# A change to a kernel

A Trainium2 kernel in Tile for eight cores. Each change is traced through the code before it is run; then its result is given, and at the end why.

## The inputs

From the reference program:

~~~python
kernel_name = 'mk_macaron_d1_jaxref_r8_aba1bb'
~~~

The reference program's inputs, by name, type and shape, before any split over the cores:

~~~text
L0_attn_x: bfloat16 [16, 256, 128]
L0_attn_w_q: bfloat16 [16, 128, 64]
L0_attn_w_k: bfloat16 [16, 128, 64]
L0_attn_w_v: bfloat16 [16, 128, 64]
L0_attn_w_o: bfloat16 [1024, 128]
L0_ffn_gate_weight: bfloat16 [8, 128]
L0_ffn_ln_gamma: bfloat16 [128]
L0_ffn_ln_beta: bfloat16 [128]
L0_ffn_wi: bfloat16 [8, 128, 512]
L0_ffn_wo: bfloat16 [8, 512, 128]
L0_ffn_conf_w1: bfloat16 [64, 128]
L0_ffn_conf_b1: bfloat16 [64]
L0_ffn_conf_w2: bfloat16 [1, 64]
L0_ffn_conf_b2: bfloat16 [1]
L0_ffn_comp_w: bfloat16 [1, 128]
L0_ffn_comp_b: bfloat16 [1]
~~~

## The kernel

This version passes the check below.

~~~python
import concourse.bass as bass
import concourse.tile as tile
from concourse import mybir
from concourse.libnrt import get_dma_mask_from_physical, logical_to_physical_core_id
from concourse.masks import make_identity
F32 = mybir.dt.float32
BF = mybir.dt.bfloat16
F16 = mybir.dt.float16
ALU = mybir.AluOpType
ACTF = mybir.ActivationFunctionType
AX = mybir.AxisListType
EPS = 1e-5
NE = 8
CAP = 256
NSLOT = 1024
LIM = 128
RLO, RHI = 1e-30, 1e30
I32 = mybir.dt.int32
ALL = [list(range(8))]
def input_shard_spec():
    return {"L0_attn_x": (("core_a", "core_b", "hbm"), None, None)}
def kernel(tc, ins, outs):
    nc = tc.nc
    ins = {k: v[tuple(slice(None) for _ in v.shape)] for k, v in ins.items()}
    outs = [o[tuple(slice(None) for _ in o.shape)] for o in outs]
    V, S, T, G = nc.vector, nc.scalar, nc.tensor, nc.gpsimd
    with (
        tc.sbuf_pool(name="cst", bufs=1) as cst,
        tc.sbuf_pool(name="wk", bufs=1) as wk,
        tc.sbuf_pool(name="rot", bufs=2) as rot,
        tc.psum_pool(name="pa", bufs=2) as pa,
        tc.psum_pool(name="pb", bufs=4) as pb,
        tc.manual_schedule(engines={mybir.EngineType.PE, mybir.EngineType.Activation, mybir.EngineType.DVE}),
    ):
        def psA(dtype=F32, w=1024):
            return pa.tile([128, w], dtype, name="psA", tag="psA")
        def psB(dtype=F32, w=512):
            return pb.tile([128, w], dtype, name="psB", tag="psB")
        X = wk.tile([128, 4, 128], BF, name="X")
        gw = cst.tile([10, 128], BF, name="gw")
        nc.sync.dma_start(out=X[:].rearrange("p (b r) h -> p b r h", b=2),
                          in_=ins["L0_attn_x"].rearrange("b (p r) h -> p b r h", r=2))
        nc.scalar.dma_start(out=gw[0:8, :], in_=ins["L0_ffn_gate_weight"])
        nc.scalar.dma_start(out=gw[8:9, :], in_=ins["L0_ffn_ln_gamma"].rearrange("(o h) -> o h", o=1))
        nc.sync.dma_start(out=gw[9:10, :], in_=ins["L0_ffn_ln_beta"].rearrange("(o h) -> o h", o=1))
        WI = cst.tile([128, NE, 512], BF, name="WI")
        WO = cst.tile([128, NE, 4, 128], BF, name="WO")
        nc.sync.dma_start(out=WI[:], in_=ins["L0_ffn_wi"].rearrange("e h i -> h e i"))
        nc.sync.dma_start(out=WO[:], in_=ins["L0_ffn_wo"].rearrange("e (p c) h -> p e c h", c=4))
        WQ = cst.tile([128, 16, 64], BF, name="WQ")
        WK = cst.tile([128, 16, 64], BF, name="WK")
        WV = cst.tile([128, 16, 64], BF, name="WV")
        WP = cst.tile([128, 8, 128], BF, name="WP")
        WIv = WI[:].rearrange("h e (i c) -> h e i c", c=4)
        S.preload_act_table_set("natural_log_exp_and_others")
        ones = cst.tile([128, 512], BF, name="ones")
        V.memset(ones[:], 1.0)
        eps1 = cst.tile([128, 1], F32, name="eps1")
        V.memset(eps1[:], EPS)
        eps2 = cst.tile([128, 1], F32, name="eps2")
        V.memset(eps2[:], EPS * EPS)
        pid = V.partition_id()
        idb = cst.tile([128, 128], BF, name="idb")
        make_identity(nc, idb[:])
        tie = cst.tile([128, NE], F32, name="tie")
        G.iota(tie[:], pattern=[[1, NE]], base=0, channel_multiplier=0, allow_small_or_imprecise_dtypes=True)
        us = cst.tile([128, 128], BF, name="us")
        G.affine_select(out=us[:], in_=ones[:, 0:128], pattern=[[1, 128]], compare_op=ALU.is_gt, fill=0.0,
                        base=0, channel_multiplier=-1)
        ui = cst.tile([128, 128], BF, name="ui")
        G.affine_select(out=ui[:], in_=ones[:, 0:128], pattern=[[1, 128]], compare_op=ALU.is_ge, fill=0.0,
                        base=0, channel_multiplier=-1)
        class Moe:
            pass
        def warm(n, w=512):
            p = psB()
            for _ in range(n):
                T.matmul(p[:, 0:w], ones[:, 0:128], ones[:, 0:w], start=True, stop=True)
        def m_new(x, nm):
            M = Moe()
            M.x, M.nm = x, nm
            for f in ("st", "mv", "r", "nb", "xn", "xnT", "mx", "oh", "d", "rk", "slot", "base", "gk", "pl", "pr", "cnt", "rx", "pd"):
                setattr(M, f, {})
            return M
        def tl(M, f, b, shape, dt=F32):
            if b in getattr(M, f):
                return getattr(M, f)[b]
            t = wk.tile(shape, dt, name=f"{M.nm}{f}{b}")
            getattr(M, f)[b] = t
            return t
        def m_stat(M, b, i):
            if i == 0:
                tl(M, "st", b, [128, 2, 6])
                tl(M, "mv", b, [128, 2, 2])
            V.bn_stats(out=M.st[b][:, i, :], in_=M.x[b][:, i, :])
            if i == 1:
                for k in range(2):
                    V.bn_aggr(out=M.mv[b][:, k, :], in_=M.st[b][:, k, :])
        def m_rs(M, b, two=True):
            a = wk.tile([128, 2], F32, name=f"{M.nm}a{b}")
            if two:
                S.activation(a[:], M.mv[b][:, :, 1], ACTF.Ln, scale=1.0 + EPS, bias=eps2[:])
            else:
                S.activation(a[:], M.mv[b][:, :, 1], ACTF.Ln, bias=eps1[:])
            S.activation(tl(M, "rx", b, [128, 2])[:], a[:], ACTF.Exp, scale=-0.5)
            if not two:
                M.r[b] = M.rx[b]
        def m_r1(M, b):
            a = wk.tile([128, 2], F32, name=f"{M.nm}a1{b}")
            S.activation(a[:], M.mv[b][:, :, 1], ACTF.Ln, bias=eps1[:])
            S.activation(tl(M, "r", b, [128, 2])[:], a[:], ACTF.Exp, scale=-0.5)
        def m_xn(M, b, engines):
            r, mv = M.rx[b], M.mv[b]
            xn = tl(M, "xn", b, [128, 2, 128], BF)
            if "S" in engines:
                nb = tl(M, "nb", b, [128, 2])
                V.scalar_tensor_tensor(out=nb[:], in0=mv[:, :, 0], scalar=-1.0, in1=r[:], op0=ALU.mult,
                                       op1=ALU.mult)
            for i in range(2):
                if engines[i] == "S":
                    S.activation(xn[:, i, :], M.x[b][:, i, :], ACTF.Identity, scale=r[:, i:i + 1],
                                 bias=nb[:, i:i + 1])
                else:
                    (V if engines[i] == "V" else G).tensor_scalar(
                        out=xn[:, i, :], in0=M.x[b][:, i, :], scalar1=mv[:, i, 0:1], scalar2=r[:, i:i + 1],
                        op0=ALU.subtract, op1=ALU.mult)
        def m_tr(M, b):
            pt = psB(BF, 1024)
            for i in range(2):
                T.transpose(pt[:, i * 128:(i + 1) * 128], M.xn[b][:, i, :], idb[:])
            xnT = tl(M, "xnT", b, [128, 256], BF)
            V.tensor_copy(xnT[:], pt[:, 0:256])
        def mm(o, l, rr, st=False, last=False):
            T.matmul(o, l, rr, start=st, stop=last, skip_group_check=True)
        def m_logit(M, b):
            pl = M.pl[b] = psB()
            for i, g in enumerate((bh, bl)):
                mm(pl[:, 0:16], ones[:, 0:128], g[:].rearrange("p j e -> p (j e)"), st=i == 0)
            for i in range(2):
                for g in (gh, gl):
                    mm(pl[:, 8 * i:8 * i + 8], M.xnT[b][:, i * 128:(i + 1) * 128], g[:], last=g is gl)
        def b8(t2):
            return t2.unsqueeze(2).to_broadcast([128, 2, 8])
        def be(t8):
            return t8.unsqueeze(1).to_broadcast([128, 2, 8])
        def m_top(M, b):
            L = M.pl[b][:, 0:16].rearrange("p (j e) -> p j e", j=2)
            mx = tl(M, "mx", b, [128, 2])
            V.tensor_reduce(out=mx[:], in_=L, axis=AX.X, op=ALU.max)
            oh = tl(M, "oh", b, [128, 2, 8], BF)
            V.tensor_tensor(out=oh[:], in0=L, in1=b8(mx[:]), op=ALU.is_ge)
            d = tl(M, "d", b, [128, 2, 8])
            V.tensor_tensor(out=d[:], in0=L, in1=b8(mx[:]), op=ALU.subtract)
        def m_rank(M, b):
            pr = M.pr[b] = psB()
            oh = M.oh[b]
            f = oh[:].rearrange("p j e -> p (j e)")
            if b == 1:
                for q in range(2):
                    mm(pr[:, 0:16].rearrange("p (j e) -> p j e", j=2), ones[:, 0:128], be(M.oh[0][:, q, :]), st=q == 0)
            mm(pr[:, 0:16], us[:], f, st=b == 0)
            mm(pr[:, 0:8], us[:], oh[:, 1, :])
            mm(pr[:, 8:16], ui[:], oh[:, 0, :], last=True)
            if b == 1:
                pc = psB()
                for q in range(4):
                    mm(pc[:, 0:8], ones[:, 0:128], M.oh[q // 2][:, q % 2, :], st=q == 0, last=q == 3)
                S.copy(tl(M, "cnt", 0, [128, 8])[:], pc[:, 0:8])
        def m_slot(M, b):
            prv = M.pr[b][:, 0:16].rearrange("p (j e) -> p j e", j=2)
            ok = wk.tile([128, 2, 8], F32, name=f"{M.nm}ok{b}")
            V.scalar_tensor_tensor(out=ok[:], in0=prv, scalar=float(LIM), in1=M.oh[b][:], op0=ALU.is_lt, op1=ALU.mult)
            sl = wk.tile([128, 2, 8], F32, name=f"{M.nm}sl{b}")
            V.tensor_tensor(out=sl[:], in0=prv, in1=be(ebase[:]), op=ALU.add)
            V.tensor_tensor(out=sl[:], in0=sl[:], in1=ok[:], op=ALU.mult)
            slot = tl(M, "slot", b, [128, 2])
            V.tensor_reduce(out=slot[:], in_=sl[:], axis=AX.X, op=ALU.add)
            rk = tl(M, "rk", b, [128, 2, 8])
            V.tensor_copy(rk[:], prv)
        def m_base(M, b):
            hr = wk.tile([128, 2, 2], F32, name=f"{M.nm}hr{b}")
            G.tensor_scalar(out=hr[:, 0, :], in0=M.r[b][:, 0:2], scalar1=0.5, scalar2=1.0, op0=ALU.mult, op1=ALU.add)
            G.tensor_tensor(out=hr[:, 1, :], in0=M.mv[b][:, :, 0], in1=M.r[b][:, 0:2], op=ALU.mult)
            G.tensor_scalar(out=hr[:, 1, :], in0=hr[:, 1, :], scalar1=-0.5, scalar2=None, op0=ALU.mult)
            base = tl(M, "base", b, [128, 2, 128])
            for i in range(2):
                G.tensor_scalar(out=base[:, i, :], in0=M.x[b][:, i, :], scalar1=hr[:, 0, i:i + 1],
                                scalar2=hr[:, 1, i:i + 1], op0=ALU.mult, op1=ALU.add)
        def m_dsel(M, hf, j):
            V.tensor_scalar(out=M.D[:, hf, j, :], in0=iota[:, hf * 512:(hf + 1) * 512],
                            scalar1=M.slot[j // 2][:, j % 2:j % 2 + 1], scalar2=None, op0=ALU.is_equal)
        def m_disp(M, hf, j):
            if j == 0:
                M.pd[hf] = psB()
            T.matmul(M.pd[hf][:], M.xn[j // 2][:, j % 2, :], M.D[:, hf, j, :], start=j == 0, stop=j == 3)
        def second(M):
            r2 = wk.tile([128, 4, 8], F32, name="o_r2", tag="o_r2")
            for b in range(2):
                rb = r2[:, 2 * b:2 * b + 2, :]
                V.tensor_scalar(out=rb, in0=M.rk[b][:], scalar1=float(LIM - 1), scalar2=0.0, op0=ALU.subtract,
                                op1=ALU.max)
                V.tensor_tensor(out=rb, in0=rb, in1=M.oh[b][:], op=ALU.mult)
            with tc.For_i(0, NE, 1) as e:
                s2 = wk.tile([128, 4], F32, name="o_s2", tag="o_s2")
                V.tensor_copy(s2[:], r2[:, :, bass.ds(e, 1)].rearrange("p j o -> p (j o)"))
                D2 = wk.tile([128, 4, 128], BF, name="o_D2", tag="o_D2")
                p2 = psB()
                c2 = psB(BF, 1024)
                for j in range(4):
                    V.tensor_scalar(out=D2[:, j, :], in0=iota[:, 0:128], scalar1=s2[:, j:j + 1], scalar2=None,
                                    op0=ALU.is_equal)
                    T.matmul(p2[:, 0:128], M.xn[j // 2][:, j % 2, :], D2[:, j, :], start=j == 0, stop=j == 3)
                for j in range(4):
                    T.transpose(c2[:, j * 128:(j + 1) * 128], D2[:, j, :], idb[:])
                C2 = wk.tile([128, 512], BF, name="o_C2", tag="o_C2")
                V.tensor_copy(C2[:], c2[:, 0:512])
                X2 = wk.tile([128, 128], BF, name="o_X2", tag="o_X2")
                V.tensor_scalar(out=X2[:], in0=p2[:, 0:128], scalar1=gam, scalar2=bet, op0=ALU.mult, op1=ALU.add)
                wi2 = wk.tile([128, 512], BF, name="o_wi", tag="o_wi")
                V.tensor_copy(wi2[:], WI[:, bass.ds(e, 1), :].rearrange("h o i -> h (o i)"))
                wo2 = wk.tile([128, 4, 128], BF, name="o_wo", tag="o_wo")
                V.tensor_copy(wo2[:], WO[:, bass.ds(e, 1), :, :].rearrange("p o c h -> p (o c) h"))
                wi2v = wi2[:].rearrange("h (i c) -> h i c", c=4)
                h2 = psA()
                for c in range(4):
                    T.matmul(h2[:, c * 128:(c + 1) * 128], wi2v[:, :, c], X2[:], start=True, stop=True)
                H2 = wk.tile([128, 4, 128], BF, name="o_H2", tag="o_H2")
                S.activation(H2[:].rearrange("p c t -> p (c t)"), h2[:, 0:512], ACTF.Gelu)
                o2 = h2[:, 512:640]
                for c in range(4):
                    T.matmul(o2, H2[:, c, :], wo2[:, c, :], start=c == 0, stop=c == 3)
                e2 = wk.tile([128, 128], BF, name="o_e2", tag="o_e2")
                V.tensor_copy(e2[:], o2)
                q2 = psA()
                for j in range(4):
                    T.matmul(q2[:, j * 128:(j + 1) * 128], C2[:, j * 128:(j + 1) * 128], e2[:], start=True, stop=True)
                for j in range(4):
                    V.scalar_tensor_tensor(out=M.base[j // 2][:, j % 2, :], in0=q2[:, j * 128:(j + 1) * 128],
                                           scalar=M.gk[j // 2][:, j % 2:j % 2 + 1], in1=M.base[j // 2][:, j % 2, :], op0=ALU.mult, op1=ALU.add)
        def m_alloc(M):
            M.D = wk.tile([128, 2, 4, 512], BF, name="D", tag="D")
            M.XT = wk.tile([128, NSLOT], BF, name="XT", tag="XT")
            M.C = wk.tile([128, NE, 512], BF, name="C", tag="C")
        def m_main(M, emit, done, pre=None, last=False):
            nm = M.nm
            D, XT, C = M.D, M.XT, M.C
            cnt = M.cnt[0]
            every = wk.tile([128, 8, 8], F32, name=nm + "every")
            with tc.collective(replica_groups=ALL, shared_outs=[every[:]], sems=1) as cc:
                (rs,) = cc.sems
                cc.remote_dma_broadcast_einops(every[:], cnt[:], remote_sem=rs, repeat="R p e -> S p R e")
                cc.wait_inc(rs, 16, acquire=[every[:]])
            for b in range(2):
                S.activation(M.d[b][:], M.d[b][:], ACTF.Exp)
            S.preload_act_table(ACTF.Gelu)
            s16 = wk.tile([128, 4], F16, name=nm + "s16")
            for b in range(2):
                S.copy(s16[:, 2 * b:2 * b + 2], M.slot[b][:])
            phs, eos, pos = {}, {}, {}
            def ffn1(k):
                ph = phs[k] = psA()
                for a in range(2):
                    e = 2 * k + a
                    for c in range(4):
                        o = a * 512 + c * 128
                        T.matmul(ph[:, o:o + 128], WIv[:, e, :, c], XT[:, e * 128:(e + 1) * 128],
                                 start=True, stop=True)
            Hs = {}
            def gelu(k):
                H = Hs[k] = rot.tile([128, 2, 4, 128], BF, name="H", bufs=3)
                S.activation(H[:].rearrange("p a c t -> p (a c t)"), phs[k][:], ACTF.Gelu)
            def ffn2(k):
                po = pos[k] = psB()
                for a in range(2):
                    for c in range(4):
                        T.matmul(po[:, a * 128:(a + 1) * 128], Hs[k][:, a, c, :], WO[:, 2 * k + a, c, :],
                                 start=c == 0, stop=c == 3)
            def evac(k):
                eo = eos[k] = rot.tile([128, 256], BF, name="eo", bufs=3)
                V.tensor_copy(eo[:], pos[k][:, 0:256])
            def onehots(k):
                for e in (2 * k, 2 * k + 1):
                    V.tensor_scalar(out=C[:, e, :], in0=bc[:], scalar1=pidx[:, e:e + 1], scalar2=None, op0=ALU.is_equal)
            for hf in range(2):
                for j in range(4):
                    if (hf, j) not in done:
                        m_dsel(M, hf, j)
                for j in range(4):
                    if (hf, j) not in done:
                        m_disp(M, hf, j)
                if hf == 0:
                    S.activation(XT[:, 0:512], M.pd[0][:], ACTF.Identity, scale=gam, bias=bet)
            V.tensor_scalar(out=XT[:, 512:1024], in0=M.pd[1][:], scalar1=gam, scalar2=bet, op0=ALU.mult, op1=ALU.add)
            cm = wk.tile([128, 1], F32, name=nm + "cm")
            flag = wk.tile([128, 1], I32, name=nm + "flag")
            V.tensor_reduce(out=cm[:], in_=cnt[:], axis=AX.X, op=ALU.max)
            V.tensor_scalar(out=flag[:], in0=cm[:], scalar1=float(LIM), scalar2=None, op0=ALU.is_gt)
            ffn1(0)
            gelu(0)
            pbc = psB(F16, 1024)
            for j in range(4):
                T.transpose(pbc[:, j * 128:(j + 1) * 128], s16[:, j:j + 1].to_broadcast([128, 128]), id16[:])
            bc = wk.tile([128, 512], F16, name=nm + "bc")
            V.tensor_copy(bc[:], pbc[:, 0:512])
            if pre:
                pre()
            ffn1(1)
            gelu(1)
            onehots(0)
            more = nc.values_load(flag[0:1, 0:1], min_val=0, max_val=1)
            for b in range(2):
                if b not in M.base:
                    m_base(M, b)
            onehots(1)
            ffn1(2)
            gelu(2)
            ffn2(0)
            evac(0)
            onehots(2)
            pcs = [psB(), psB()]
            def comb(k):
                for j in range(4):
                    for a in range(2):
                        i = j % 2
                        T.matmul(pcs[j // 2][:, i * 128:(i + 1) * 128], C[:, 2 * k + a, j * 128:(j + 1) * 128],
                                 eos[k][:, a * 128:(a + 1) * 128], start=(k == 0 and a == 0 and i == 0),
                                 stop=(k == 3 and a == 1), skip_group_check=True)
            sm = wk.tile([128, 4], F32, name=nm + "sm")
            off = wk.tile([128, 8], F32, name=nm + "off")
            em = wk.tile([128, 8, 8], F32, name=nm + "em")
            wt = wk.tile([128, 4], F32, name=nm + "wt")
            grs = [wk.tile([128, 2, 8], F32, name=f"{nm}gr{b}") for b in range(2)]
            ffn1(3)
            gelu(3)
            ffn2(1)
            comb(0)
            evac(1)
            for b in range(2):
                V.tensor_reduce(out=sm[:, 2 * b:2 * b + 2], in_=M.d[b][:], axis=AX.X, op=ALU.add)
            V.tensor_tensor(out=em[:], in0=every[:].rearrange("p r e -> p e r"),
                            in1=mask[:].unsqueeze(1).to_broadcast([128, 8, 8]), op=ALU.mult)
            onehots(3)
            V.reciprocal(wt[:], sm[:])
            V.tensor_reduce(out=off[:], in_=em[:], axis=AX.X, op=ALU.add)
            ffn2(2)
            comb(1)
            evac(2)
            for b in range(2):
                V.tensor_tensor(out=grs[b][:], in0=M.rk[b][:], in1=be(off[:]), op=ALU.add)
            ffn2(3)
            comb(2)
            evac(3)
            for b in range(2):
                V.scalar_tensor_tensor(out=grs[b][:], in0=grs[b][:], scalar=float(CAP), in1=M.oh[b][:],
                                       op0=ALU.is_lt, op1=ALU.mult)
            for b in range(2):
                gk = tl(M, "gk", b, [128, 2])
                V.tensor_reduce(out=gk[:], in_=grs[b][:], axis=AX.X, op=ALU.add)
            for b in range(2):
                V.scalar_tensor_tensor(out=M.gk[b][:], in0=M.gk[b][:], scalar=0.5, in1=wt[:, 2 * b:2 * b + 2],
                                       op0=ALU.mult, op1=ALU.mult)
            comb(3)
            with tc.If(more > 0):
                second(M)
            if not last:
                S.preload_act_table_set("natural_log_exp_and_others")
            for b in range(2):
                for i in range(2):
                    emit(2 * b + i, pcs[b][:, i * 128:(i + 1) * 128], M.gk[b][:, i:i + 1], M.base[b][:, i, :])
        M1 = m_new([X[:, 0:2, :], X[:, 2:4, :]], "m1")
        for j in range(4):
            m_stat(M1, j // 2, j % 2)
        pgw = psB(BF, 1024)
        T.transpose(pgw[:, 0:10], gw[:], idb[0:10, 0:10])
        gate10 = cst.tile([128, 10], F32, name="gate10")
        S.copy(gate10[:], pgw[:, 0:10])
        gate, gam, bet = gate10[:, 0:8], gate10[:, 8:9], gate10[:, 9:10]
        gg = cst.tile([128, 8], F32, name="gg")
        G.tensor_scalar(out=gg[:], in0=gate, scalar1=gam, scalar2=None, op0=ALU.mult)
        gh = cst.tile([128, 8], BF, name="gh")
        gl = cst.tile([128, 8], BF, name="gl")
        G.tensor_copy(gh[:], gg[:])
        G.tensor_tensor(out=gl[:], in0=gg[:], in1=gh[:], op=ALU.subtract)
        bg = cst.tile([128, 8], F32, name="bg")
        G.tensor_scalar(out=bg[:], in0=gate, scalar1=bet, scalar2=None, op0=ALU.mult)
        G.tensor_scalar(out=tie[:], in0=tie[:], scalar1=-(2.0 ** -24), scalar2=None, op0=ALU.mult)
        G.tensor_tensor(out=bg[:], in0=bg[:], in1=tie[:], op=ALU.add)
        bh = cst.tile([128, 2, 8], BF, name="bh")
        bl = cst.tile([128, 2, 8], BF, name="bl")
        bgb = bg[:].unsqueeze(1).to_broadcast([128, 2, 8])
        G.tensor_copy(bh[:], bgb)
        G.tensor_tensor(out=bl[:], in0=bgb, in1=bh[:], op=ALU.subtract)
        m_rs(M1, 0)
        m_rs(M1, 1)
        ebase = cst.tile([128, NE], F32, name="ebase")
        G.iota(ebase[:], pattern=[[128, NE]], base=1, channel_multiplier=0, allow_small_or_imprecise_dtypes=True)
        iota = cst.tile([128, NSLOT], F16, name="iota")
        G.iota(iota[:], pattern=[[1, NSLOT]], base=1, channel_multiplier=0, allow_small_or_imprecise_dtypes=True)
        id16 = cst.tile([128, 128], F16, name="id16")
        G.tensor_copy(id16[:], idb[:])
        pidx = cst.tile([128, NE], F32, name="pidx")
        G.iota(pidx[:], pattern=[[128, NE]], base=1, channel_multiplier=1, allow_small_or_imprecise_dtypes=True)
        mtab = cst.tile([128, 8, 8], F32, name="mtab")
        G.memset(mtab[:], 1.0)
        G.affine_select(out=mtab[:], in_=mtab[:], pattern=[[1, 8], [-1, 8]], compare_op=ALU.is_gt, fill=0.0,
                        base=0, channel_multiplier=0)
        vaug = wk.tile([128, 4, 16, 65], BF, name="vaug")
        G.memset(vaug[:, :, :, 64:65], 1.0)
        m_xn(M1, 0, "VS")
        m_xn(M1, 1, "VS")
        m_r1(M1, 0)
        m_r1(M1, 1)
        warm(4)
        m_tr(M1, 0)
        m_tr(M1, 1)
        warm(1)
        m_logit(M1, 0)
        m_logit(M1, 1)
        m_top(M1, 0)
        m_top(M1, 1)
        warm(1)
        m_rank(M1, 0)
        m_rank(M1, 1)
        warm(3)
        m_slot(M1, 0)
        m_slot(M1, 1)
        for w, src in ((WQ, ins["L0_attn_w_q"].rearrange("h d k -> d h k")),
                       (WK, ins["L0_attn_w_k"].rearrange("h d k -> d h k")),
                       (WV, ins["L0_attn_w_v"].rearrange("h d k -> d h k")),
                       (WP, ins["L0_attn_w_o"].rearrange("(c p) d -> p c d", p=128))):
            V.memset(w[0:1, 0, 0:1], 0.0)
            nc.sync.dma_start(out=w[:], in_=src)
        m_alloc(M1)
        mask = cst.tile([128, 8], F32, name="mask")
        x1 = [wk.tile([128, 2, 128], F32, name=f"x1{b}") for b in range(2)]
        A = m_new(x1, "at")
        def emit1(j, pcj, wkj, basej):
            b, i = divmod(j, 2)
            V.scalar_tensor_tensor(out=x1[b][:, i, :], in0=pcj, scalar=wkj, in1=basej, op0=ALU.mult, op1=ALU.add)
            if i == 1:
                if b == 1:
                    m_xn(A, 0, "VS")
                m_stat(A, b, 0)
                m_stat(A, b, 1)
                m_rs(A, b, two=False)
        m_main(M1, emit1, (), pre=lambda: V.tensor_copy(
            mask[:], mtab[:, bass.ds(pid, 1), :].rearrange("p a r -> p (a r)")))
        base2 = {}
        x2 = [wk.tile([128, 2, 128], F32, name=f"x2{b}") for b in range(2)]
        QK = wk.tile([128, 16, 512], BF, name="QK")
        wqf = WQ[:].rearrange("d h k -> d (h k)")
        wkf = WK[:].rearrange("d h k -> d (h k)")
        wvf = WV[:].rearrange("d h k -> d (h k)")
        def a_base(b):
            hr = wk.tile([128, 2, 2], F32, name=f"athr{b}")
            G.tensor_scalar(out=hr[:, 0, :], in0=A.r[b][:, 0:2], scalar1=1.0, scalar2=None, op0=ALU.add)
            G.tensor_tensor(out=hr[:, 1, :], in0=A.mv[b][:, :, 0], in1=A.r[b][:, 0:2], op=ALU.mult)
            G.tensor_scalar(out=hr[:, 1, :], in0=hr[:, 1, :], scalar1=-1.0, scalar2=None, op0=ALU.mult)
            bs = base2[b] = wk.tile([128, 2, 128], F32, name=f"base2{b}")
            for i in range(2):
                G.tensor_scalar(out=bs[:, i, :], in0=x1[b][:, i, :], scalar1=hr[:, 0, i:i + 1],
                                scalar2=hr[:, 1, i:i + 1], op0=ALU.mult, op1=ALU.add)
        def vproj(j, hf, on_dve=False):
            p = psB()
            T.matmul(p[:], A.xnT[j // 2][:, (j % 2) * 128:(j % 2 + 1) * 128], wvf[:, hf * 512:(hf + 1) * 512],
                     start=True, stop=True)
            (V.tensor_copy if on_dve else S.copy)(vaug[:, j, hf * 8:(hf + 1) * 8, 0:64],
                                                  p[:].rearrange("p (h k) -> p h k", h=8))
        def qkproj(u):
            b, hp = divmod(u, 8)
            p = psB()
            for i, w in enumerate((wqf, wkf)):
                T.matmul(p[:, i * 256:(i + 1) * 256], w[:, hp * 128:(hp + 1) * 128], A.xnT[b][:], start=True, stop=True)
            V.tensor_copy(QK[:, u, :], p[:])
        PTs, zns, zts, paccs = {}, {}, {}, {}
        rcs = wk.tile([128, 16, 4], F32, name="rcs")
        def score(u):
            ps = psA()
            for mi in range(2):
                for a in range(2):
                    T.matmul(ps[:, a * 512 + mi * 256:a * 512 + mi * 256 + 256],
                             QK[64 * a:64 * a + 64, u, 256 + mi * 128:256 + mi * 128 + 128],
                             QK[64 * a:64 * a + 64, u, 0:256], start=True, stop=True)
            PT = PTs[u] = rot.tile([128, 2, 2, 256], BF, name="PT", bufs=3)
            S.activation(PT[:].rearrange("p a m q -> p (a m q)"), ps[:], ACTF.Exp, scale=0.125)
        def pv(u, mid=None):
            b, hp = divmod(u, 8)
            PT = PTs[u]
            pz = psB()
            for qt in range(2):
                for a in range(2):
                    o = (qt * 2 + a) * 65
                    for mi in range(2):
                        T.matmul(pz[:, o:o + 65], PT[:, a, mi, qt * 128:(qt + 1) * 128],
                                 vaug[:, 2 * b + mi, 2 * hp + a, :], start=mi == 0, stop=mi == 1)
            pzv = pz[:, 0:260].rearrange("p (g k) -> p g k", g=4)
            rc = rcs[:, u, :]
            V.reciprocal(rc, pzv[:, :, 64])
            if mid:
                mid()
            if hp % 2 == 0:
                zns[u // 2] = rot.tile([128, 2, 256], BF, name="zn", bufs=3)
            V.tensor_tensor(out=zns[u // 2][:, :, (hp % 2) * 128:(hp % 2 + 1) * 128].rearrange(
                                "p q (a k) -> p q a k", a=2),
                            in0=pzv[:, :, 0:64].rearrange("p (q a) k -> p q a k", q=2),
                            in1=rc.rearrange("p (q a) -> p q a", q=2).unsqueeze(3).to_broadcast([128, 2, 2, 64]),
                            op=ALU.mult)
        def ztr(g):
            pzt = psB(BF, 1024)
            for qt in range(2):
                for c in range(2):
                    T.transpose(pzt[:, (qt * 2 + c) * 128:(qt * 2 + c + 1) * 128],
                                zns[g][:, qt, c * 128:(c + 1) * 128], idb[:])
            zT = zts[g] = rot.tile([128, 512], BF, name="zT", bufs=6)
            V.tensor_copy(zT[:], pzt[:, 0:512])
        def zproj(g):
            b, k = divmod(g, 4)
            if k == 0:
                paccs[b] = psB()
            po = paccs[b]
            for qt in range(2):
                for c in range(2):
                    mm(po[:, qt * 128:(qt + 1) * 128], zts[g][:, (qt * 2 + c) * 128:(qt * 2 + c + 1) * 128],
                       WP[:, 2 * k + c, :], st=k == 0 and c == 0 and qt == 0, last=k == 3 and c == 1)
        M3 = m_new(x2, "m3")
        def zout(b):
            for i in range(2):
                V.tensor_tensor(out=x2[b][:, i, :], in0=paccs[b][:, i * 128:(i + 1) * 128], in1=base2[b][:, i, :],
                                op=ALU.add)
        def attn_max():
            QKF = QK[:].rearrange("p u t -> p (u t)")
            VF = vaug[:].rearrange("p j h k -> p j (h k)")
            Z2 = wk.tile([128, 4, 1024], BF, name="g_Z")
            with tc.For_i(0, 8, 1) as hp:
                qk = wk.tile([128, 2, 512], BF, name="g_q", tag="g_q")
                vd = wk.tile([128, 4, 130], BF, name="g_v", tag="g_v")
                for b in range(2):
                    V.tensor_copy(qk[:, b, :], QKF[:, bass.ds(hp * 512 + b * 4096, 512)])
                V.tensor_copy(vd[:], VF[:, :, bass.ds(hp * 130, 130)])
                for b in range(2):
                    for a in range(2):
                        for qt in range(2):
                            p = slice(64 * a, 64 * a + 64)
                            ps = psB()
                            T.matmul(ps[:, 0:256], qk[p, b, qt * 128:qt * 128 + 128],
                                     qk[p, b, 256:512], start=True, stop=True)
                            nm = wk.tile([128, 1], F32, name="g_nm", tag="g_nm")
                            V.tensor_reduce(out=nm[:], in_=ps[:, 0:256], axis=AX.X, op=ALU.max)
                            V.tensor_scalar(out=nm[:], in0=nm[:], scalar1=-0.125, scalar2=None, op0=ALU.mult)
                            P = wk.tile([128, 256], BF, name="g_P", tag="g_P")
                            S.activation(P[:], ps[:, 0:256], ACTF.Exp, scale=0.125, bias=nm[:])
                            pt = psB(BF, 1024)
                            for mi in range(2):
                                T.transpose(pt[:, mi * 128:(mi + 1) * 128], P[:, mi * 128:(mi + 1) * 128], idb[:])
                            PT = wk.tile([128, 256], BF, name="g_PT", tag="g_PT")
                            V.tensor_copy(PT[:], pt[:, 0:256])
                            pz = psB()
                            for mi in range(2):
                                T.matmul(pz[:, 0:65], PT[:, mi * 128:(mi + 1) * 128],
                                         vd[:, 2 * b + mi, a * 65:a * 65 + 65],
                                         start=mi == 0, stop=mi == 1)
                            rc = wk.tile([128, 1], F32, name="g_rc", tag="g_rc")
                            V.reciprocal(rc[:], pz[:, 64:65])
                            V.tensor_scalar(out=Z2[:, 2 * b + qt, bass.ds(hp * 128 + a * 64, 64)],
                                            in0=pz[:, 0:64], scalar1=rc[:], scalar2=None, op0=ALU.mult)
            for j in range(4):
                zt = wk.tile([128, 1024], BF, name="g_zt", tag="g_zt")
                pt = psB(BF, 1024)
                for c in range(8):
                    T.transpose(pt[:, c * 128:(c + 1) * 128], Z2[:, j, c * 128:(c + 1) * 128], idb[:])
                V.tensor_copy(zt[:], pt[:])
                po = psB()
                for c in range(8):
                    T.matmul(po[:, 0:128], zt[:, c * 128:(c + 1) * 128], WP[:, c, :], start=c == 0, stop=c == 7)
                V.tensor_tensor(out=x2[j // 2][:, j % 2, :], in0=po[:, 0:128], in1=base2[j // 2][:, j % 2, :], op=ALU.add)
        m_xn(A, 1, "GG")
        warm(5)
        m_tr(A, 0)
        warm(1)
        qkproj(0)
        qkproj(1)
        vproj(0, 0)
        score(0)
        vproj(1, 0)
        qkproj(2)
        a_base(0)
        a_base(1)
        todo = {
            1: [lambda: vproj(0, 1)],
            2: [lambda: vproj(1, 1)],
            4: [lambda: m_tr(A, 1)],
            5: [lambda: vproj(2, 0)],
            6: [lambda: vproj(3, 0)],
            7: [lambda: vproj(2, 1)],
            8: [lambda: vproj(3, 1)],
            11: [lambda: [zproj(g) for g in range(4)], lambda: zout(0), lambda: m_stat(M3, 0, 0), lambda: m_stat(M3, 0, 1)],
            12: [lambda: m_rs(M3, 0), lambda: m_xn(M3, 0, "GG")],
            13: [lambda: m_r1(M3, 0)],
            14: [lambda: m_base(M3, 0)],
            15: [lambda: ztr(6), lambda: m_tr(M3, 0), lambda: m_alloc(M3)],
        }
        for u in range(16):
            if u + 1 < 16:
                score(u + 1)
            nxt = (lambda: qkproj(u + 3)) if u + 3 < 16 else None
            if u > 0:
                pv(u - 1, nxt)
            else:
                nxt()
            if u >= 4 and u % 2 == 0:
                ztr((u - 4) // 2)
            for f in todo.get(u, ()):
                f()
        inr = wk.tile([128, 64], BF, name="inr")
        aflag = wk.tile([128, 1], I32, name="aflag")
        def in_range():
            rcf = rcs[:].rearrange("p u g -> p (u g)")
            V.tensor_scalar(out=inr[:], in0=rcf, scalar1=RLO, scalar2=None, op0=ALU.is_ge)
            V.scalar_tensor_tensor(out=inr[:], in0=rcf, scalar=RHI, in1=inr[:], op0=ALU.is_le, op1=ALU.mult)
        m_logit(M3, 0)
        zproj(4)
        pv(15)
        zproj(5)
        zproj(6)
        m_top(M3, 0)
        ztr(7)
        m_rank(M3, 0)
        in_range()
        warm(1)
        zproj(7)
        zout(1)
        pok = psB()
        T.matmul(pok[:, 0:64], ones[:, 0:128], inr[:], start=True, stop=True)
        lowest = wk.tile([128, 1], F32, name="lowest")
        V.tensor_reduce(out=lowest[:], in_=pok[:, 0:64], axis=AX.X, op=ALU.min)
        warm(6)
        m_stat(M3, 1, 0)
        V.tensor_scalar(out=aflag[:], in0=lowest[:], scalar1=127.5, scalar2=None, op0=ALU.is_lt)
        m_stat(M3, 1, 1)
        m_rs(M3, 1)
        m_slot(M3, 0)
        unsafe = nc.values_load(aflag[0:1, 0:1], min_val=0, max_val=1)
        with tc.If(unsafe > 0):
            attn_max()
            for b in range(2):
                m_stat(M3, b, 0)
                m_stat(M3, b, 1)
                m_rs(M3, b)
            m_xn(M3, 0, "SG")
            m_tr(M3, 0)
            m_logit(M3, 0)
            m_top(M3, 0)
            m_rank(M3, 0)
            m_slot(M3, 0)
            m_r1(M3, 0)
            m_base(M3, 0)
        m_xn(M3, 1, "VS")
        m_dsel(M3, 0, 0)
        m_disp(M3, 0, 0)
        m_r1(M3, 1)
        m_tr(M3, 1)
        m_dsel(M3, 0, 1)
        m_disp(M3, 0, 1)
        warm(1)
        m_logit(M3, 1)
        m_dsel(M3, 1, 0)
        m_disp(M3, 1, 0)
        m_top(M3, 1)
        m_dsel(M3, 1, 1)
        m_rank(M3, 1)
        m_disp(M3, 1, 1)
        warm(2)
        m_slot(M3, 1)
        x3 = wk.tile([128, 4, 128], BF, name="x3")
        def emit3(j, pcj, wkj, basej):
            V.scalar_tensor_tensor(out=x3[:, j, :], in0=pcj, scalar=wkj, in1=basej, op0=ALU.mult, op1=ALU.add)
        m_main(M3, emit3, ((0, 0), (0, 1), (1, 0), (1, 1)), last=True)
        fin = wk.tile([128, 7, 512], BF, name="fin")
        G.memset(fin[:], 0.0)
        with tc.collective(replica_groups=ALL, shared_outs=[fin[:]], sems=1) as cc:
            (rs,) = cc.sems
            for arm in tc.SwitchCoreId([mybir.EngineType.Pool], n=128):
                rank = arm.logical % 8
                phys = [logical_to_physical_core_id(arm.logical - rank + q) for q in range(8)]
                masks = [get_dma_mask_from_physical(phys[q], phys[0]) for q in range(8)]
                if rank:
                    cc.remote_dma(fin[:, rank - 1, :], x3[:].rearrange("p j h -> p (j h)"), remote_sem=rs,
                                  pid=phys[0] % 8, routing_id=arm.pa.rid, dma_engine_mask=masks[rank])
                else:
                    cc.wait_entry_barrier(synchronizes=[fin[:]])
                    cc.wait_inc(rs, sum(bin(m).count("1") for m in masks[1:]), acquire=[fin[:]])
        o = outs[0].rearrange("(r b) (p a) h -> p r b (a h)", b=2, a=2)
        nc.sync.dma_start(out=o[:, 0], in_=x3[:].rearrange("p (b a) h -> p b (a h)", b=2))
        nc.sync.dma_start(out=o[:, 1:8], in_=fin[:].rearrange("p r (b f) -> p r b f", b=2))
~~~

## The check

Each version is built for the chip and then run in the instruction-level simulator with its race detector on. The run must end, and the outputs must be finite and agree with the reference within bounds. A version can fail by a data race, a semaphore race, a deadlock, NaN or inf, wrong values, a read of memory that it has not written, or a refusal by the build. The simulator fills memory that was never written with NaN and refuses most reads of bytes that still belong to an earlier tile. Tile gives a tile its slot at its first write; tiles of one tag take their slots in the order in which the code first writes them, while other ready work may be reordered; a deadlock over slots is found when the kernel is built.

## Change 1, to the kernel above

~~~diff
--- before.py
+++ after.py
@@ -523,6 +523,10 @@
                     mm(po[:, qt * 128:(qt + 1) * 128], zts[g][:, (qt * 2 + c) * 128:(qt * 2 + c + 1) * 128],
                        WP[:, 2 * k + c, :], st=k == 0 and c == 0 and qt == 0, last=k == 3 and c == 1)
         M3 = m_new(x2, "m3")
+        fin = wk.tile([128, 7, 512], BF, name="fin")
+        def clear_fin(k):
+            V.memset(fin[0:1, k, 0:1], 0.0)
+            G.memset(fin[:, k, :], 0.0)
         def zout(b):
             for i in range(2):
                 V.tensor_tensor(out=x2[b][:, i, :], in0=paccs[b][:, i * 128:(i + 1) * 128], in1=base2[b][:, i, :],
@@ -588,11 +592,12 @@
         todo = {
             1: [lambda: vproj(0, 1)],
             2: [lambda: vproj(1, 1)],
-            4: [lambda: m_tr(A, 1)],
-            5: [lambda: vproj(2, 0)],
-            6: [lambda: vproj(3, 0)],
-            7: [lambda: vproj(2, 1)],
-            8: [lambda: vproj(3, 1)],
+            3: [lambda: clear_fin(0), lambda: clear_fin(1)],
+            4: [lambda: m_tr(A, 1), lambda: clear_fin(2)],
+            5: [lambda: vproj(2, 0), lambda: clear_fin(3)],
+            6: [lambda: vproj(3, 0), lambda: clear_fin(4)],
+            7: [lambda: vproj(2, 1), lambda: clear_fin(5)],
+            8: [lambda: vproj(3, 1), lambda: clear_fin(6)],
             11: [lambda: [zproj(g) for g in range(4)], lambda: zout(0), lambda: m_stat(M3, 0, 0), lambda: m_stat(M3, 0, 1)],
             12: [lambda: m_rs(M3, 0), lambda: m_xn(M3, 0, "GG")],
             13: [lambda: m_r1(M3, 0)],
@@ -656,12 +661,13 @@
             m_base(M3, 0)
         m_xn(M3, 1, "VS")
         m_dsel(M3, 0, 0)
+        warm(4)
         m_disp(M3, 0, 0)
         m_r1(M3, 1)
         m_tr(M3, 1)
         m_dsel(M3, 0, 1)
         m_disp(M3, 0, 1)
-        warm(1)
+        warm(2)
         m_logit(M3, 1)
         m_dsel(M3, 1, 0)
         m_disp(M3, 1, 0)
@@ -675,8 +681,6 @@
         def emit3(j, pcj, wkj, basej):
             V.scalar_tensor_tensor(out=x3[:, j, :], in0=pcj, scalar=wkj, in1=basej, op0=ALU.mult, op1=ALU.add)
         m_main(M3, emit3, ((0, 0), (0, 1), (1, 0), (1, 1)), last=True)
-        fin = wk.tile([128, 7, 512], BF, name="fin")
-        G.memset(fin[:], 0.0)
         with tc.collective(replica_groups=ALL, shared_outs=[fin[:]], sems=1) as cc:
             (rs,) = cc.sems
             for arm in tc.SwitchCoreId([mybir.EngineType.Pool], n=128):
~~~

### Trace

1. The diff, hunk by hunk.
 - After `M3 = m_new(x2, "m3")`: `fin` (wk pool, `[128, 7, 512]` BF, 7168 bytes per partition) is now created there, with `clear_fin(k)`: a DVE memset of `fin[0:1, k, 0:1]`, then a Pool memset of `fin[:, k, :]`.
 - `todo`: key 3 is new with k = 0, 1; keys 4 to 8 keep their entries and add k = 2 to 6.
 - After the `If(unsafe > 0)`: `warm(4)` is added before `m_disp(M3, 0, 0)`, taking one more `psB` tile; `warm(1)` becomes `warm(2)`, one tile as before with one more matmul.
 - At the end: the old `fin` tile and its single `G.memset(fin[:], 0.0)` go.

2. Does every byte of `fin` still get written before it is read? The loop is `for u in range(16)` with `for f in todo.get(u, ()): f()`. At u=3 k=0 and k=1 run; at u=4 k=2; at u=5 k=3; at u=6 k=4; at u=7 k=5; at u=8 k=6. That is seven values, 0 through 6, and the dim is 7. Each Pool memset covers 128 partitions by 512 elements, so 7 x 512 = 3584 elements per partition, the whole tile. The lambdas hold constants, so no late binding changes k. The readers, `in_=fin[:]...` in the final DMA on all ranks and the collective, come later. The step finds full coverage.

3. Are the old entries of `todo` intact? Key 4 still begins with `m_tr(A, 1)`, keys 5 to 8 with `vproj(2, 0)`, `(3, 0)`, `(2, 1)`, `(3, 1)`. Nothing was lost, so `vaug` and `A.xnT[1]` are filled for units 8 to 15 as before.

4. Do the two memsets of `clear_fin` race? DVE writes element 0 of slice k on partition 0, and Pool writes the same element. Both go through one tile handle, so Tile records a write-after-write between two engines and gives the Pool instruction a wait on the DVE one. Both values are 0.0. Pool consequently cannot begin slice k before DVE reaches that place in its order. Different k touch disjoint bytes: 1024-byte slices. The operands are SBUF only, and the Trainium skill's GPSIMD page lists `memset` among its operations; no PSUM is touched. The one-element form on DVE has no input, so no rule about input quadrants enters. DVE sharing its port pair with Pool costs time alone.

5. Can the Pool waits make a cycle? Around this span Pool has `m_xn(A, 1, "GG")` and the `a_base` calls before, and `m_xn(M3, 0, "GG")` from u=12 and `m_base(M3, 0)` at u=14 after. Each Pool clear waits for a DVE memset placed earlier in the code, and that DVE memset waits for nothing on `fin`, which has no earlier user. `m_tr(A, 1)` at u=4 needs the `GG` normalisation; that depends on x1 statistics, not on `fin`. All edges point forward in program order; no cycle forms.

6. Does the earlier clear open a race with the remote writes? The risky bytes are those of core 0's `fin`, which ranks 1 to 7 fill with `cc.remote_dma(fin[:, rank - 1, :], ...)`. A clear landing after a peer's data would erase it. The collective names `shared_outs=[fin[:]]`, and core 0 does `cc.wait_entry_barrier(synchronizes=[fin[:]])`. The collective's entry is therefore tied to that tile, and the preceding accesses to it are now fourteen memsets rather than one. The removed block carried no wait of its own beyond the memset's dependency, which the new memsets carry too. Peers write only inside this collective, which stands in code after both `If` blocks and the count exchange. The receive count `sum(bin(m).count("1") for m in masks[1:])` is unchanged, and `rs` belongs to the same `tc.collective`. Between u=8 and the collective no line writes `fin`: `attn_max`, `second`, and `emit3` use other names. Program order is still clear, then entry, then data, then `acquire=[fin[:]]`, then the DMA out.

7. Could the slot or the space fail? `fin` now lives from u=3 to the end, through `attn_max` (`g_Z` 8192, `g_q` 2048, `g_v` 1040, `g_zt` 2048) and `second`. The large holdings are QK 16384, vaug 8320, D 8192, C 8192, WI and WO 8192 each, four projection weights 2048 each, and rot H 6144, PT 6144, zT 6144, zn 3072. With the smaller tiles the sum stays well short of the roughly 208 KiB usable. The name `fin` has one creation only, so its bufs=1 slot is never asked for twice.

8. Does the added `warm(4)` starve the four `psB` slots? Before it, `paccs[1]` ended with `zout(1)`, `pok` with `lowest`, `pl[0]` with `m_top(M3, 0)`, and `pr[0]` with `m_slot(M3, 0)`; tiles in the `If` end there. So the earlier tiles have their last readers ahead in code, and a slot comes free without anything behind `warm`. The warm tile has PE writes only and can be released once its four matmuls end. After it come `pd[0]`, the `m_tr` tile, the second warm, `pl[1]`, `pd[1]`. Long-lived are `pd[0]` and `pd[1]`; the tiles from `pd[0]` onward keep the same order and number, so the later peak is unchanged.

9. Are the new matmuls legal? `p[:, 0:512]` is 2048 bytes, one bank, with `ones` written at the start. Each has `start=True, stop=True`, so repeats overwrite, and nobody reads the result. The Trainium skill's PSUM page says `first_mm` clears bits over the whole bank; the warm tile is in a slot of its own, so `pd[0]`'s bits are untouched. `pd[0]` begins with `start=j == 0` afterwards, and its accumulation through j=3 sits in its own bank. `warm(2)` adds one more such overwrite in a tile already there.

10. Weighing. Coverage, ordering, space, and PSUM slots all close. The riskiest new access is the Pool clear of `fin[:, k, :]` against peers' remote writes; `shared_outs=[fin[:]]` with its tracked accesses closes it. The forecast is that this version passes.

Verdict before the run: it passes the check (chance of passing: 91 in 100).

### Result

The version passed the check.

## Why change 1 passed

A near version read memory that it had not written, or went out of bounds:

~~~text
concourse.bass_interp.WorkerFailure: Worker process crashed during simulation: 2 (exit code 1), 3 (exit code 1), 5 (exit code 1), 7 (exit code 1)
Worker 2 raised RuntimeError: Attempt to read data for sbuf tensor fin_1884 (id: 279) accessed memory that's uninitialized
(The other workers' errors are in this exception's `raised`, and on stderr.)
~~~

From that version to this one:

~~~diff
--- before.py
+++ after.py
@@ -524,4 +524,8 @@
                        WP[:, 2 * k + c, :], st=k == 0 and c == 0 and qt == 0, last=k == 3 and c == 1)
         M3 = m_new(x2, "m3")
+        fin = wk.tile([128, 7, 512], BF, name="fin")
+        def clear_fin(k):
+            V.memset(fin[0:1, k, 0:1], 0.0)
+            G.memset(fin[:, k, :], 0.0)
         def zout(b):
             for i in range(2):
@@ -589,9 +593,10 @@
             1: [lambda: vproj(0, 1)],
             2: [lambda: vproj(1, 1)],
-            4: [lambda: m_tr(A, 1)],
-            5: [lambda: vproj(2, 0)],
-            6: [lambda: vproj(3, 0)],
-            7: [lambda: vproj(2, 1)],
-            8: [lambda: vproj(3, 1)],
+            3: [lambda: clear_fin(0), lambda: clear_fin(1)],
+            4: [lambda: m_tr(A, 1), lambda: clear_fin(2)],
+            5: [lambda: vproj(2, 0), lambda: clear_fin(3)],
+            6: [lambda: vproj(3, 0), lambda: clear_fin(4)],
+            7: [lambda: vproj(2, 1), lambda: clear_fin(5)],
+            8: [lambda: vproj(3, 1), lambda: clear_fin(6)],
             11: [lambda: [zproj(g) for g in range(4)], lambda: zout(0), lambda: m_stat(M3, 0, 0), lambda: m_stat(M3, 0, 1)],
             12: [lambda: m_rs(M3, 0), lambda: m_xn(M3, 0, "GG")],
@@ -657,4 +662,5 @@
         m_xn(M3, 1, "VS")
         m_dsel(M3, 0, 0)
+        warm(4)
         m_disp(M3, 0, 0)
         m_r1(M3, 1)
@@ -662,5 +668,5 @@
         m_dsel(M3, 0, 1)
         m_disp(M3, 0, 1)
-        warm(1)
+        warm(2)
         m_logit(M3, 1)
         m_dsel(M3, 1, 0)
@@ -676,5 +682,4 @@
             V.scalar_tensor_tensor(out=x3[:, j, :], in0=pcj, scalar=wkj, in1=basej, op0=ALU.mult, op1=ALU.add)
         m_main(M3, emit3, ((0, 0), (0, 1), (1, 0), (1, 1)), last=True)
-        fin = wk.tile([128, 7, 512], BF, name="fin")
         with tc.collective(replica_groups=ALL, shared_outs=[fin[:]], sems=1) as cc:
             (rs,) = cc.sems
~~~

The final DMA, `in_=fin[:].rearrange("p r (b f) -> p r b f", b=2)`, stands outside the core switch, so every core reads all seven slices of its own `fin`. Remote data does not fill them everywhere. In the switch, only the `else` arm (rank 0) has `cc.wait_inc(rs, ..., acquire=[fin[:]])`; the seven other ranks send with `cc.remote_dma` and receive nothing. On those ranks the clear is the only writer.

In the near version `fin` is made just before the collective and no line writes it locally. Its message says so: worker 2 read sbuf tensor `fin_1884`, which was "uninitialized", and workers 2, 3, 5 and 7 crashed. Worker 1 (core 0) is not in the list, but neither are 4, 6 and 8, so the list alone does not tell the receiver from the senders. The message names no instruction, but the output DMA is the only line that reads `fin`.

In the passing version `G.memset(fin[:, k, :], 0.0)` runs for k = 0 to 6: two at u=3 and one at each of u=4 to 8. That is 7 × 512 = 3584 elements on 128 partitions, the whole tile. On rank 0 the clears come before the collective opens, and the collective names `shared_outs=[fin[:]]`, so a clear cannot erase a peer's slice. The rule comes from the code and the message: each byte that the DMA reads needs a writer on that core.

The trace in hindsight. The forecast was right. Step 2 decided it: it counted k = 0 to 6 over the seven slices and named the output DMA as a reader on all ranks, which is what the near version's failure turns on. Step 6 covered the opposite danger, a clear landing after a peer's data, through `shared_outs=[fin[:]]`. One phrase of step 2 is wrong without effect on the forecast: it lists the collective among the readers of `fin`, but `cc.remote_dma` only writes core 0's copy and rank 0's arm only synchronizes on it, so the output DMA is the sole reader. The pass settles the doubts over space, the extra `warm(4)` slot and the order of the DVE and Pool memsets for the simulator; a chip was not run.

To carry over. When a clear of a collective's receive buffer is moved or split, check that its pieces still cover every byte that each core later reads, above all on the cores that only send, and that all pieces stand before the opening of the collective that names the buffer in `shared_outs`.
